# A change to a kernel

A Trainium2 kernel in raw Bass. Each change is traced through the code before it is run; then its result is given, and at the end why.

## The inputs

From the reference program:

~~~python
kernel_name = 'mk_xattn_ffn_d1_seqx_r4_8e6f6d'
~~~

The reference program's inputs, by name, type and shape:

~~~text
x: float32 [2, 1024, 256]
ctx_1024: float32 [2, 77, 256]
L0_xattn_W: float32 [256, 256]
L0_xattn_b: float32 [256]
L0_ffn_wf: float32 [256, 256]
L0_ffn_uf: float32 [256, 256]
L0_ffn_bf: float32 [256]
L0_ffn_wi: float32 [256, 256]
L0_ffn_ui: float32 [256, 256]
L0_ffn_bi: float32 [256]
L0_ffn_wc: float32 [256, 256]
L0_ffn_uc: float32 [256, 256]
L0_ffn_bc: float32 [256]
L0_ffn_wo: float32 [256, 256]
L0_ffn_uo: float32 [256, 256]
L0_ffn_bo: float32 [256]
L0_ffn_in_c: float32 [256]
~~~

## The kernel

This version passes the check below. Lines that stand in the diff are not repeated here, as marked.

~~~python
from contextlib import ExitStack
import concourse.bass as bass
from concourse import mybir
F32 = mybir.dt.float32
F32R = mybir.dt.float32r
ALU = mybir.AluOpType
ACT = mybir.ActivationFunctionType
AX = mybir.AxisListType
P = 128
STEPS, ROWS, D = 2, 1024, 256
KEYS = 77
KC = D // P
GROUPS = 2
SLAB = ROWS // GROUPS
TILES = SLAB // P
SLABS = GROUPS * STEPS
# ... lines 17 to 22 stand in the diff
    with ExitStack() as ctx:
        def sb(name, shape, dt=F32):
            return ctx.enter_context(nc.sbuf_tensor(name, shape, dt))
        def psum(name):
            return ctx.enter_context(nc.psum_tensor(name, [P, 512], F32))
        def sem(name):
            return ctx.enter_context(nc.semaphore(name))
        X = sb("X", [P, SLABS, TILES, D])
        XT = sb("XT", [P, 2, KC, SLAB])
        CW = sb("CW", [P, KC, D + STEPS * KEYS])
        W = sb("W", [P, KC, HEAD + 1, D])
# ... lines 34 to 47 stand in the diff
        T_T = sb("T_T", [P, KC, STEPS * KEYS])
        Tc_T = sb("Tc_T", [P, KC, STEPS * KEYS])
        T_rows = sb("T_rows", [KEYS, STEPS, D])
        bias0 = sb("bias0", [P, GATES * KC])
        bias1 = sb("bias1", [P, GATES * KC])
        bias_u = sb("bias_u", [P, GATES * KC])
        st1 = sb("st1", [P, SLABS, TILES, 6])
        mv1 = sb("mv1", [P, SLABS, TILES, 2])
        ve1 = sb("ve1", [P, SLABS, TILES])
        rstd1 = sb("rstd1", [P, SLABS, TILES])
        st2 = sb("st2", [P, SLABS, TILES, 6])
        mv2 = sb("mv2", [P, SLABS, TILES, 2])
        ve2 = sb("ve2", [P, SLABS, TILES])
        rstd2 = sb("rstd2", [P, SLABS, TILES])
        row_max = sb("row_max", [P, SLABS, TILES])
        exp_bias = sb("exp_bias", [P, SLABS, TILES])
        row_sum = sb("row_sum", [P, SLABS, TILES])
        row_rec = sb("row_rec", [P, SLABS, TILES])
        probs = sb("probs", [P, SLABS, TILES, KEYS])
        probs_n = sb("probs_n", [P, SLABS, TILES, KEYS])
        probs_T = sb("probs_T", [KEYS, 2, SLAB])
        H = sb("H", [P, 2, TILES, D])
        HT_hi = sb("HT_hi", [P, SLABS, KC, SLAB], F32R)
        HT_lo = sb("HT_lo", [P, SLABS, KC, SLAB], F32R)
        gate = sb("gate", [P, GATES, KC, SLAB])
        keep = sb("keep", [P, KC, SLAB])
        add = sb("add", [P, KC, SLAB])
# ... lines 75 to 86 stand in the diff
        stored = [sem(f"stored{j}") for j in range(TILES)]
# ... lines 88 to 101 stand in the diff
        s_trows = sem("s_trows")
        s_tc = sem("s_tc")
        s_trc = sem("s_trc")
        s_bps = sem("s_bps")
        s_bu = sem("s_bu")
        s_bias = sem("s_bias")
        s_st1, s_mv1, s_ve1, s_rstd1 = (sem(n) for n in ("s_st1", "s_mv1", "s_ve1", "s_rstd1"))
        s_scores = sem("s_scores")
        s_max = sem("s_max")
        s_ebias = sem("s_ebias")
        s_exp = sem("s_exp")
        s_rec = sem("s_rec")
        s_pn = sem("s_pn")
        s_pT = sem("s_pT")
        s_pTc = sem("s_pTc")
        s_att = sem("s_att")
        s_x1 = sem("s_x1")
        s_st2, s_mv2, s_ve2, s_rstd2 = (sem(n) for n in ("s_st2", "s_mv2", "s_ve2", "s_rstd2"))
        s_h = sem("s_h")
        s_hT = sem("s_hT")
        s_hhi = sem("s_hhi")
        s_hlo = sem("s_hlo")
        s_ring = sem("s_ring")
        s_act = sem("s_act")
        s_keep = sem("s_keep")
        s_add = sem("s_add")
# ... lines 128 to 133 stand in the diff
        def gate_of(i):
            return i // GATES, i % GATES
        block = ctx.enter_context(nc.Block())
        @block.sync
        def _(sp):
            sp.dma_start(CW[:], ctx_w).then_inc(l_cw, 16)
            sp.dma_start(vec[:], vecs).then_inc(l_vec, 16)
            def load_slab(s):
                if s >= 2:
                    sp.wait_ge(s_scores, s - 1)
                sp.dma_start(XT[:, s % 2], xT[:, s]).then_inc(l_xT[s], 16)
                g, t = s // STEPS, s % STEPS
# ... lines 146 to 159 stand in the diff
                    sp.wait_ge(s_y, g * TILES + j + 1)
                    rows = out[:, g * SLAB:(g + 1) * SLAB, :].rearrange("t (p j) d -> p j t d", j=TILES)
                    sp.dma_start(rows[:, j], X[:, STEPS * g:STEPS * (g + 1), j]).then_inc(stored[j], 16)
            for j in range(TILES):
# ... lines 164 to 179 stand in the diff
                pool.wait_ge(s_ve1, s + 1)
                nc.gpsimd.tensor_tensor(rstd1[:, s], ve1[:, s], neg_half[:], ALU.pow).then_inc(s_rstd1, 1)
            def deviation2(s):
                pool.wait_ge(s_mv2, TILES * (s + 1))
# ... lines 184 to 209 stand in the diff
            nc.scalar.activation(warm[:], warm[:], ACT.Exp).then_inc(s_warm, 1)
            def exponentials(s):
                act.wait_ge(s_ebias, s + 1)
                for j in range(TILES):
                    e = nc.scalar.activation(probs[:, s, j], p_scores[:, j * KEYS:(j + 1) * KEYS], ACT.Exp,
                                             bias=exp_bias[:, s, j:j + 1], scale=rstd1[:, s, j:j + 1],
                                             accum_out=row_sum[:, s, j:j + 1])
                    e.then_inc(s_exp, 1)
            def probs_T_copy(s):
                act.wait_ge(s_pT, s + 1)
                if s >= 2:
                    act.wait_ge(s_att, 2 * (s - 1))
                nc.scalar.copy(probs_T[:, s % 2], p_probsT[0:KEYS, :]).then_inc(s_pTc, 1)
            def h_hi(s):
                for k in range(KC):
                    act.wait_ge(s_hT, KC * s + k + 1)
                    nc.scalar.copy(HT_hi[:, s, k], p_slab[k][:]).then_inc(s_hhi, 1)
            def gate_tanh(g, t, i):
                n = first["gates", g, t] + i
                oc, q = gate_of(i)
                act.wait_ge(s_ring, n + 1)
                if (t, i) == (0, 0):
                    act.wait_ge(s_bias, 4)
                if (g, t) != (0, 0):
                    act.wait_ge(s_keep, 4 * g + 2 * t + oc - 1)
                    act.wait_ge(s_add, 4 * g + 2 * t + oc - 1)
                bias = (bias0, bias1)[t]
                c = q * KC + oc
                nc.scalar.activation(gate[:, q, oc], p_ring[n % RING][:], ACT.Tanh, bias=bias[:, c:c + 1],
                                     scale=1.0 if q == 2 else 0.5).then_inc(s_act, 1)
            def c_hi(g, t, oc):
                act.wait_ge(s_c, 4 * g + 2 * t + oc + 1)
# ... lines 242 to 279 stand in the diff
            gate_tanh(0, 1, 0)
            exponentials(3)
# ... lines 282 to 291 stand in the diff
                gate_tanh(1, 0, i)
            h_hi(3)
            for i in range(3, 5):
                gate_tanh(1, 0, i)
            c_hi(1, 0, 0)
            gate_tanh(1, 0, 5)
            c_hi(1, 0, 1)
            for j in range(TILES):
                head_tanh(0, j)
            for i in range(5):
                gate_tanh(1, 1, i)
            c_hi(1, 1, 0)
            gate_tanh(1, 1, 5)
            c_hi(1, 1, 1)
            for j in range(TILES):
                head_tanh(1, j)
# ... lines 308 to 313 stand in the diff
                    nc.vector.bn_stats(st1[:, s, j], X[:, s, j]).then_inc(s_st1, 1)
                for j in range(TILES):
                    dve.wait_ge(s_st1, TILES * s + j + 1)
                    nc.vector.bn_aggr(mv1[:, s, j], st1[:, s, j]).then_inc(s_mv1, 1)
            def score_max(s):
                dve.wait_ge(s_scores, s + 1)
                nc.vector.tensor_reduce(row_max[:, s], p_scores[:, 0:TILES * KEYS].rearrange("p (j k) -> p j k", j=TILES),
                                        AX.X, ALU.max).then_inc(s_max, 1)
                dve.wait_ge(s_max, s + 1)
                dve.wait_ge(s_rstd1, s + 1)
                nc.vector.scalar_tensor_tensor(exp_bias[:, s], row_max[:, s], -1.0, rstd1[:, s], ALU.mult,
                                               ALU.mult).then_inc(s_ebias, 1)
            def normalise(s):
                dve.wait_ge(s_exp, TILES * (s + 1))
                nc.vector.reciprocal(row_rec[:, s], row_sum[:, s]).then_inc(s_rec, 1)
                dve.wait_ge(s_rec, s + 1)
                rec = row_rec[:, s].unsqueeze(2).to_broadcast([P, TILES, KEYS])
                nc.vector.tensor_tensor(probs_n[:, s], probs[:, s], rec, ALU.mult).then_inc(s_pn, 1)
            def residual(s):
# ... lines 333 to 339 stand in the diff
                    nc.vector.bn_stats(st2[:, s, j], X[:, s, j]).then_inc(s_st2, 1)
                for j in range(TILES):
                    dve.wait_ge(s_st2, TILES * s + j + 1)
                    nc.vector.bn_aggr(mv2[:, s, j], st2[:, s, j]).then_inc(s_mv2, 1)
            def layernorm(s):
                dve.wait_ge(s_rstd2, s + 1)
                if s >= 2:
                    dve.wait_ge(s_hT, KC * (s - 1))
                for j in range(TILES):
                    nc.vector.tensor_scalar(H[:, s % 2, j], X[:, s, j], mv2[:, s, j, 0:1], rstd2[:, s, j:j + 1],
                                            ALU.subtract, ALU.mult).then_inc(s_h, 1)
            def h_lo(s):
                for k in range(KC):
                    dve.wait_ge(s_hhi, KC * s + k + 1)
                    nc.vector.tensor_tensor(HT_lo[:, s, k], p_slab[k][:], HT_hi[:, s, k].bitcast(F32),
                                            ALU.subtract).then_inc(s_hlo, 1)
            def state(g, t, oc):
                n = first["gates", g, t] + GATES * oc
                done = 4 * g + 2 * t + oc
                dve.wait_ge(s_act, n + 1)
                if done >= 2:
                    dve.wait_ge(s_c, done - 1)
                if t == 0:
                    nc.vector.tensor_scalar(keep[:, oc], gate[:, 0, oc], 1.0, vec[:, V_C0 + oc:V_C0 + oc + 1],
                                            ALU.add, ALU.mult).then_inc(s_keep, 1)
                else:
                    nc.vector.scalar_tensor_tensor(keep[:, oc], gate[:, 0, oc], 1.0, C[:, 0, oc],
                                                   ALU.add, ALU.mult).then_inc(s_keep, 1)
                dve.wait_ge(s_act, n + GATES)
                nc.vector.scalar_tensor_tensor(add[:, oc], gate[:, 1, oc], 1.0, gate[:, 2, oc],
                                               ALU.add, ALU.mult).then_inc(s_add, 1)
                dve.wait_ge(s_keep, done + 1)
# ... lines 372 to 386 stand in the diff
            dve.wait_ge(l_vec, 16)
            for oc in range(KC):
                nc.vector.tensor_scalar(T_T[:, oc], p_scores[:, oc * 256:oc * 256 + STEPS * KEYS],
                                        vec[:, V_ATTN + oc:V_ATTN + oc + 1], None, ALU.add).then_inc(s_tT, 1)
            stats1(0)
            dve.wait_ge(s_tmean, 1)
            for oc in range(KC):
                nc.vector.tensor_tensor(Tc_T[:, oc], T_T[:, oc], p_probsT[:, 0:STEPS * KEYS],
                                        ALU.subtract).then_inc(s_tc, 1)
# ... lines 396 to 430 stand in the diff
            normalise(3)
            state(0, 1, 0)
            residual(3)
            c_lo(0, 1, 0)
            state(0, 1, 1)
            c_lo(0, 1, 1)
# ... lines 437 to 453 stand in the diff
            def scores(s):
                t = s % STEPS
                pe.wait_ge(l_xT[s], 16)
                pe.wait_ge(s_tc, KC)
                if s >= 1:
                    pe.wait_ge(s_exp, TILES * s)
                for j in range(TILES):
                    for k in range(KC):
                        last = mm(p_scores[:, j * KEYS:(j + 1) * KEYS], XT[:, s % 2, k, j * P:(j + 1) * P],
                                  Tc_T[:, k, t * KEYS:(t + 1) * KEYS], start=(k == 0), stop=(k == KC - 1))
                last.then_inc(s_scores, 1)
            def probs_turn(s):
                pe.wait_ge(s_pn, s + 1)
                if s >= 1:
                    pe.wait_ge(s_pTc, s)
                for j in range(TILES):
                    last = nc.tensor.transpose(p_probsT[0:KEYS, j * P:(j + 1) * P], probs_n[:, s, j], ident[:])
                last.then_inc(s_pT, 1)
            def attend(s):
# ... lines 473 to 487 stand in the diff
                                                   ident[:])
# ... lines 489 to 494 stand in the diff
                s = STEPS * g + t
# ... lines 496 to 505 stand in the diff
                                  (HT_hi, HT_lo)[b][:, s, k], start=(k == 0 and a == b),
                                  stop=(t == 0 and k == KC - 1 and a == 1))
                if t == 0:
                    last.then_inc(s_ring, 1)
            def gate_u(g, i):
                oc, q = gate_of(i)
                n = first["gates", g, 1] + i
                if g == 0 and i == 0:
                    pe.wait_ge(s_ulo, KC)
                for k in range(KC):
                    if i == 0:
                        pe.wait_ge(s_clo, 4 * g + k + 1)
                    for a, b in split3(k):
                        last = mm(p_ring[n % RING][:], (U_hi, U_lo)[a][:, k, q, oc * P:(oc + 1) * P],
                                  (C_hi, C_lo)[b][:, 0, k], start=False, stop=(k == KC - 1 and a == 1))
# ... lines 521 to 555 stand in the diff
            last.then_inc(s_tmean, 1)
            pe.wait_ge(s_ident, 1)
            for t in range(STEPS):
                for oc in range(KC):
                    last = nc.tensor.transpose(p_slab[0][0:KEYS, t * D + oc * P:t * D + (oc + 1) * P],
                                               T_T[:, oc, t * KEYS:(t + 1) * KEYS], ident[:])
# ... lines 562 to 597 stand in the diff
            gate_u(0, 2)
            gate_w(0, 1, 5)
            probs_turn(3)
            gate_u(0, 3)
            attend(3)
            gate_u(0, 4)
            gate_u(0, 5)
            for i in range(3):
                gate_w(1, 0, i)
            h_turn(3)
            for i in range(3, 6):
                gate_w(1, 0, i)
            for g in range(GROUPS):
                if g == 1:
                    for i in range(4):
                        gate_w(1, 1, i)
                    gate_u(1, 0)
                    gate_u(1, 1)
                    gate_w(1, 1, 4)
                    gate_u(1, 2)
# ... lines 618 to 631 stand in the diff
    from concourse.bass_utils import run_bass_kernel_spmd
    def rows(name):
        return np.asarray(inputs[name])
    def chunks(a):
        return a.reshape(KC, P, -1).transpose(1, 0, 2)
    x = rows("x")
    xT = x.reshape(STEPS, GROUPS, P, TILES, KC, P).transpose(5, 1, 0, 4, 3, 2).reshape(P, SLABS, KC, SLAB)
    ctx_w = np.concatenate([chunks(rows("L0_xattn_W").T), chunks(rows("ctx_1024").reshape(-1, D).T)], axis=2)
    wT = np.stack([chunks(rows("L0_ffn_" + n).T) for n in ("wf", "wi", "wc", "wo")], axis=2)
    uT = np.stack([chunks(rows("L0_ffn_" + n).T) for n in ("uf", "ui", "uc", "uo")], axis=2)
    vecs = np.concatenate([rows(n).reshape(KC, P).T for n in
                           ("L0_ffn_bf", "L0_ffn_bi", "L0_ffn_bc", "L0_xattn_b", "L0_ffn_in_c")], axis=1)
    arrays = {"x": x, "xT": xT, "ctx_w": ctx_w, "wT": wT, "uT": uT, "vecs": vecs,
              "bo": rows("L0_ffn_bo").reshape(1, D)}
    arrays = {n: np.ascontiguousarray(a) for n, a in arrays.items()}
    nc = bacc.Bacc("TRN2", target_bir_lowering=False, num_devices=1)
    aps = {n: nc.dram_tensor(n, a.shape, F32, kind="ExternalInput").ap() for n, a in arrays.items()}
    out = nc.dram_tensor("out", x.shape, F32, kind="ExternalOutput").ap()
    build(nc, out=out, **aps)
    r = run_bass_kernel_spmd(nc, [arrays], core_ids=[0])
    return r.results[0]["out"]
~~~

## The check

Each version is built for the chip and then run in the instruction-level simulator with its race detector on. The run must end, and the outputs must be finite and agree with the reference within bounds. A version can fail by a data race, a semaphore race, a deadlock, NaN or inf, wrong values, a read of memory that it has not written, or a refusal by the build. The simulator fills memory that was never written with NaN and refuses most reads of bytes that still belong to an earlier tile. The race detector takes semaphore waits and drains, with what follows from them, as order. Queue order serves between TensorE's matmuls and transposes, except in the row-tile case below; on another engine it does not order a compute instruction's write after an earlier compute instruction's read, whatever the distance. It also counts as data races, when nothing orders them, two engines on one PSUM bank and 32-partition quadrant, reads included; two matmuls from different row tiles of one tiling mode into one bank and quadrant; and two Pool instructions in which different Q7 cores both read or both write the same 16 partitions, the cores being counted from each operand's start partition. A wait on an engine's compute instruction covers its earlier compute instructions. Most reads of SBUF or PSUM bytes last written under another tensor's name are refused, padding included.

## Change 1, to the kernel above

~~~diff
--- before.py
+++ after.py
@@ -17,6 +17,7 @@
 EPS = 1e-5
 GATES = 3
 HEAD = 3
+WARM = 9
 RING = 4
 V_GATE, V_ATTN, V_C0, V_COUNT = 0, GATES * KC, GATES * KC + KC, GATES * KC + 2 * KC
 def build(nc, x, xT, ctx_w, wT, uT, vecs, bo, out):
@@ -34,14 +35,10 @@
         U = sb("U", [P, KC, HEAD + 1, D])
         W_hi = sb("W_hi", [P, KC, HEAD + 1, D], F32R)
         W_lo = sb("W_lo", [P, KC, HEAD + 1, D], F32R)
-        U_half = sb("U_half", [P, KC, HEAD + 1, D])
         U_hi = sb("U_hi", [P, KC, HEAD + 1, D], F32R)
         U_lo = sb("U_lo", [P, KC, HEAD + 1, D], F32R)
         vec = sb("vec", [P, V_COUNT])
-        bo_rows = sb("bo_rows", [33, STEPS * D])
-        bo_hilo = sb("bo_hilo", [33, STEPS * D], F32R)
-        ones_f = sb("ones_f", [33, P])
-        ones_r = sb("ones_r", [33, P], F32R)
+        bo_all = sb("bo_all", [P, D])
         ident = sb("ident", [P, P])
         mean_w = sb("mean_w", [P, P])
         neg_half = sb("neg_half", [P, TILES])
@@ -75,12 +72,16 @@
         C = sb("C", [P, 2, KC, SLAB])
         C_hi = sb("C_hi", [P, 2, KC, SLAB], F32R)
         C_lo = sb("C_lo", [P, 2, KC, SLAB], F32R)
+        head_c = sb("head_c", [P, TILES, D])
         head = sb("head", [P, TILES, STEPS, D])
         warm = sb("warm", [P, 1])
         p_scores = psum("p_scores")
         p_probsT = psum("p_probsT")
         p_slab = [psum(f"p_slab{k}") for k in range(2)]
         p_ring = [psum(f"p_ring{k}") for k in range(RING)]
+        p_head_c = [p_scores, p_probsT, *p_slab]
+        def p_att(s):
+            return p_ring[2:4] if s == 1 else p_slab
         l_cw, l_vec, l_bo, l_w, l_u = (sem(n) for n in ("l_cw", "l_vec", "l_bo", "l_w", "l_u"))
         l_x = [sem(f"l_x{s}") for s in range(SLABS)]
         l_xT = [sem(f"l_xT{s}") for s in range(SLABS)]
@@ -88,14 +89,12 @@
         s_warm = sem("s_warm")
         s_zero = sem("s_zero")
         s_ident = sem("s_ident")
-        s_ones = sem("s_ones")
+        s_half = sem("s_half")
+        s_mean = sem("s_mean")
         s_whi = sem("s_whi")
         s_wlo = sem("s_wlo")
-        s_uhalf = sem("s_uhalf")
         s_uhi = sem("s_uhi")
         s_ulo = sem("s_ulo")
-        s_bohi = sem("s_bohi")
-        s_bolo = sem("s_bolo")
         s_tps = sem("s_tps")
         s_tT = sem("s_tT")
         s_tmean = sem("s_tmean")
@@ -128,6 +127,10 @@
         s_c = sem("s_c")
         s_chi = sem("s_chi")
         s_clo = sem("s_clo")
+        s_hc = sem("s_hc")
+        s_hcb = sem("s_hcb")
+        s_pre = sem("s_pre")
+        s_tanh = sem("s_tanh")
         s_y = sem("s_y")
         first = {("gates", 0, 0): 0, ("gates", 0, 1): 6, ("gates", 1, 0): 12, ("head", 0): 18,
                  ("gates", 1, 1): 22, ("head", 1): 28}
@@ -146,14 +149,11 @@
                 rows = x[t, g * SLAB:(g + 1) * SLAB, :].rearrange("(p j) d -> p j d", j=TILES)
                 sp.dma_start(X[:, s], rows).then_inc(l_x[s], 16)
             load_slab(0)
+            load_slab(1)
             sp.dma_start(W[:], wT).then_inc(l_w, 16)
-            load_slab(1)
             sp.dma_start(U[:], uT).then_inc(l_u, 16)
-            sp.wait_ge(s_zero, 1)
-            for t in range(STEPS):
-                for p in (0, 32):
-                    sp.dma_start(bo_rows[p:p + 1, t * D:(t + 1) * D], bo).then_inc(l_bo, 16)
             load_slab(2)
+            sp.dma_start(bo_all[:], bo.to_broadcast([P, D])).then_inc(l_bo, 16)
             load_slab(3)
             for g in range(GROUPS):
                 for j in range(TILES):
@@ -164,16 +164,12 @@
                 sp.wait_ge(stored[j], 16 * GROUPS)
         @block.gpsimd
         def _(pool):
-            nc.gpsimd.memset(bo_rows[:], 0.0).then_inc(s_zero, 1)
-            nc.gpsimd.memset(mean_w[:], 1.0 / D).then_inc(s_ones, 1)
             nc.gpsimd.memset(ident[:], 0.0).then_inc(s_zero, 1)
-            pool.wait_ge(s_zero, 2)
+            pool.wait_ge(s_zero, 1)
             nc.gpsimd.affine_select(out=ident[:], in_=ident[:], compare_op=ALU.not_equal, fill=1.0, base=0,
                                     pattern=[[-1, P]], channel_multiplier=1).then_inc(s_ident, 1)
-            nc.gpsimd.memset(neg_half[:], -0.5).then_inc(s_ones, 1)
-            nc.gpsimd.memset(ones_f[:], 1.0).then_inc(s_ones, 1)
-            pool.wait_ge(s_ones, 3)
-            nc.gpsimd.tensor_copy(ones_r[:], ones_f[:]).then_inc(s_ones, 1)
+            nc.gpsimd.memset(neg_half[:], -0.5).then_inc(s_half, 1)
+            pool.wait_ge(s_half, 1)
             def deviation1(s):
                 pool.wait_ge(s_mv1, TILES * (s + 1))
                 nc.gpsimd.tensor_scalar(ve1[:, s], mv1[:, s, :, 1], EPS, 1.0, ALU.add, ALU.mult).then_inc(s_ve1, 1)
@@ -184,26 +180,24 @@
                 nc.gpsimd.tensor_scalar(ve2[:, s], mv2[:, s, :, 1], EPS, 1.0, ALU.add, ALU.mult).then_inc(s_ve2, 1)
                 pool.wait_ge(s_ve2, s + 1)
                 nc.gpsimd.tensor_tensor(rstd2[:, s], ve2[:, s], neg_half[:], ALU.pow).then_inc(s_rstd2, 1)
-            deviation1(0)
-            deviation1(1)
-            for k in range(KC):
+            def w_lo(k):
                 pool.wait_ge(s_whi, k + 1)
                 nc.gpsimd.tensor_tensor(W_lo[:, k], W[:, k], W_hi[:, k].bitcast(F32), ALU.subtract).then_inc(s_wlo, 1)
+            def u_lo(k):
+                pool.wait_ge(s_uhi, k + 1)
+                nc.gpsimd.tensor_tensor(U_lo[:, k], U[:, k], U_hi[:, k].bitcast(F32), ALU.subtract).then_inc(s_ulo, 1)
+            deviation1(0)
+            w_lo(0)
+            deviation1(1)
+            w_lo(1)
             deviation2(0)
-            pool.wait_ge(l_u, 16)
-            for k in range(KC):
-                nc.gpsimd.tensor_scalar(U_half[:, k], U[:, k], 0.5, 1.0, ALU.mult, ALU.mult).then_inc(s_uhalf, 1)
-            for k in range(KC):
-                pool.wait_ge(s_uhi, k + 1)
-                pool.wait_ge(s_uhalf, k + 1)
-                nc.gpsimd.tensor_tensor(U_lo[:, k], U_half[:, k], U_hi[:, k].bitcast(F32),
-                                        ALU.subtract).then_inc(s_ulo, 1)
-                if k == 0:
-                    deviation2(1)
-            for s in range(2, SLABS):
-                deviation1(s)
-            for s in range(2, SLABS):
-                deviation2(s)
+            deviation1(2)
+            u_lo(0)
+            deviation2(1)
+            u_lo(1)
+            deviation1(3)
+            deviation2(2)
+            deviation2(3)
         @block.scalar
         def _(act):
             act.wait_ge(s_warm, 1)
@@ -242,38 +236,36 @@
                 if g == 1 and t == 0:
                     act.wait_ge(s_ring, 12)
                 if g == 1 and t == 1:
-                    act.wait_ge(s_ring, 22)
-                nc.scalar.copy(C_hi[:, t, oc], C[:, t, oc]).then_inc(s_chi, 1)
+                    act.wait_ge(s_hc, TILES)
+                nc.scalar.mul(C_hi[:, t, oc], C[:, t, oc], 0.5).then_inc(s_chi, 1)
             def head_tanh(g, j):
-                n = first["head", g] + j
-                act.wait_ge(s_ring, n + 1)
-                if g == 1:
-                    act.wait_ge(s_y, j + 1)
-                nc.scalar.activation(head[:, j].rearrange("p t d -> p (t d)"), p_ring[n % RING][:],
-                                     ACT.Tanh).then_inc(s_act, 1)
+                act.wait_ge(s_pre, TILES * g + j + 1)
+                nc.scalar.activation(head[:, j], head[:, j], ACT.Tanh).then_inc(s_tanh, 1)
+            def w_hi(k):
+                act.wait_ge(l_w, 16)
+                nc.scalar.copy(W_hi[:, k], W[:, k]).then_inc(s_whi, 1)
+            def u_hi(k):
+                act.wait_ge(l_u, 16)
+                nc.scalar.copy(U_hi[:, k], U[:, k]).then_inc(s_uhi, 1)
             act.wait_ge(s_trows, 1)
             nc.scalar.copy(T_rows[:], p_slab[0][0:KEYS, :].rearrange("p (t d) -> p t d", t=STEPS)).then_inc(s_trc, 1)
             exponentials(0)
-            act.wait_ge(l_w, 16)
-            nc.scalar.copy(W_hi[:, 0], W[:, 0]).then_inc(s_whi, 1)
+            w_hi(0)
             probs_T_copy(0)
-            nc.scalar.copy(W_hi[:, 1], W[:, 1]).then_inc(s_whi, 1)
+            w_hi(1)
             exponentials(1)
+            u_hi(0)
             probs_T_copy(1)
-            act.wait_ge(l_u, 16)
-            nc.scalar.mul(U_hi[:, 0], U[:, 0], 0.5).then_inc(s_uhi, 1)
+            u_hi(1)
             h_hi(0)
-            nc.scalar.mul(U_hi[:, 1], U[:, 1], 0.5).then_inc(s_uhi, 1)
-            act.wait_ge(l_bo, 16 * 4)
-            nc.scalar.copy(bo_hilo[:], bo_rows[:]).then_inc(s_bohi, 1)
             gate_tanh(0, 0, 0)
+            exponentials(2)
             gate_tanh(0, 0, 1)
-            exponentials(2)
+            h_hi(1)
             gate_tanh(0, 0, 2)
             gate_tanh(0, 0, 3)
-            h_hi(1)
+            probs_T_copy(2)
             c_hi(0, 0, 0)
-            probs_T_copy(2)
             gate_tanh(0, 0, 4)
             gate_tanh(0, 0, 5)
             c_hi(0, 0, 1)
@@ -282,10 +274,10 @@
             gate_tanh(0, 1, 1)
             h_hi(2)
             gate_tanh(0, 1, 2)
+            gate_tanh(0, 1, 3)
             probs_T_copy(3)
-            gate_tanh(0, 1, 3)
+            c_hi(0, 1, 0)
             gate_tanh(0, 1, 4)
-            c_hi(0, 1, 0)
             gate_tanh(0, 1, 5)
             c_hi(0, 1, 1)
             for i in range(3):
@@ -308,6 +300,7 @@
         @block.vector
         def _(dve):
             nc.vector.memset(warm[:], 0.0).then_inc(s_warm, 1)
+            nc.vector.memset(mean_w[:], 1.0 / D).then_inc(s_mean, 1)
             def stats1(s):
                 dve.wait_ge(l_x[s], 16)
                 for j in range(TILES):
@@ -333,7 +326,7 @@
                 for i in range(2):
                     dve.wait_ge(s_att, 2 * s + i + 1)
                     nc.vector.scalar_tensor_tensor(X[:, s, 2 * i:2 * i + 2],
-                                                   p_slab[i][:].rearrange("p (j d) -> p j d", j=2), 0.0,
+                                                   p_att(s)[i][:].rearrange("p (j d) -> p j d", j=2), 0.0,
                                                    X[:, s, 2 * i:2 * i + 2], ALU.max, ALU.add).then_inc(s_x1, 1)
                 for j in range(TILES):
                     dve.wait_ge(s_x1, 2 * s + j // 2 + 1)
@@ -372,15 +365,30 @@
                 dve.wait_ge(s_add, done + 1)
                 if g == 1:
                     dve.wait_ge(s_clo, 2 * t + oc + 1)
-                    dve.wait_ge(s_chi, 2 * t + oc + 1)
                 nc.vector.scalar_tensor_tensor(C[:, t, oc], keep[:, oc], (1.0, 0.5)[t], add[:, oc],
                                                ALU.mult, ALU.add).then_inc(s_c, 1)
             def c_lo(g, t, oc):
                 dve.wait_ge(s_chi, 4 * g + 2 * t + oc + 1)
-                nc.vector.tensor_tensor(C_lo[:, t, oc], C[:, t, oc], C_hi[:, t, oc].bitcast(F32),
-                                        ALU.subtract).then_inc(s_clo, 1)
+                nc.vector.scalar_tensor_tensor(C_lo[:, t, oc], C[:, t, oc], 0.5, C_hi[:, t, oc].bitcast(F32),
+                                               ALU.mult, ALU.subtract).then_inc(s_clo, 1)
+            def head_bias(g, j):
+                if (g, j) == (0, 0):
+                    dve.wait_ge(l_bo, 16)
+                dve.wait_ge(s_hc, TILES * g + j + 1)
+                if g == 1:
+                    dve.wait_ge(s_pre, j + 1)
+                nc.vector.tensor_tensor(head_c[:, j], p_head_c[j][:, 0:D], bo_all[:], ALU.add).then_inc(s_hcb, 1)
+            def head_sum(g, j):
+                n = first["head", g] + j
+                dve.wait_ge(s_ring, n + 1)
+                dve.wait_ge(s_hcb, TILES * g + j + 1)
+                if g == 1:
+                    dve.wait_ge(s_y, j + 1)
+                c = head_c[:, j].unsqueeze(1).to_broadcast([P, STEPS, D])
+                nc.vector.tensor_tensor(head[:, j], p_ring[n % RING][:].rearrange("p (t d) -> p t d", t=STEPS), c,
+                                        ALU.add).then_inc(s_pre, 1)
             def output(g, j):
-                dve.wait_ge(s_act, first["head", g] + j + 1)
+                dve.wait_ge(s_tanh, TILES * g + j + 1)
                 x1 = X[:, STEPS * g:STEPS * (g + 1), j]
                 nc.vector.tensor_tensor(x1, head[:, j], x1, ALU.add).then_inc(s_y, 1)
             dve.wait_ge(s_tps, 1)
@@ -396,35 +404,31 @@
             score_max(0)
             stats1(1)
             normalise(0)
+            residual(0)
             score_max(1)
-            residual(0)
+            stats1(2)
+            layernorm(0)
             normalise(1)
-            layernorm(0)
             n = 2 * KC
-            dve.wait_ge(s_bps, 1)
-            nc.vector.tensor_tensor(bias_u[:], p_ring[3][:, 0:GATES * KC], vec[:, 0:GATES * KC], ALU.add).then_inc(s_bu, 1)
             nc.vector.tensor_scalar(bias1[:, 0:n], vec[:, 0:n], 0.5, None, ALU.mult).then_inc(s_bias, 1)
             nc.vector.tensor_copy(bias1[:, n:], vec[:, n:n + KC]).then_inc(s_bias, 1)
+            dve.wait_ge(s_bps, 1)
+            nc.vector.tensor_tensor(bias_u[:], p_ring[1][:, 0:GATES * KC], vec[:, 0:GATES * KC], ALU.add).then_inc(s_bu, 1)
             dve.wait_ge(s_bu, 1)
             nc.vector.tensor_scalar(bias0[:, 0:n], bias_u[:, 0:n], 0.5, None, ALU.mult).then_inc(s_bias, 1)
             nc.vector.tensor_copy(bias0[:, n:], bias_u[:, n:]).then_inc(s_bias, 1)
             h_lo(0)
             residual(1)
-            score_max_ready = 2
-            stats1(2)
+            score_max(2)
             layernorm(1)
-            score_max(score_max_ready)
+            normalise(2)
+            stats1(3)
+            h_lo(1)
             state(0, 0, 0)
-            normalise(2)
-            h_lo(1)
+            c_lo(0, 0, 0)
+            residual(2)
             state(0, 0, 1)
-            c_lo(0, 0, 0)
             c_lo(0, 0, 1)
-            dve.wait_ge(s_bohi, 1)
-            nc.vector.tensor_tensor(bo_hilo[32:33, :], bo_rows[32:33, :], bo_hilo[32:33, :].bitcast(F32),
-                                    ALU.subtract).then_inc(s_bolo, 1)
-            residual(2)
-            stats1(3)
             layernorm(2)
             score_max(3)
             h_lo(2)
@@ -437,17 +441,21 @@
             layernorm(3)
             state(1, 0, 0)
             h_lo(3)
+            c_lo(1, 0, 0)
             state(1, 0, 1)
-            c_lo(1, 0, 0)
             c_lo(1, 0, 1)
-            for j in range(TILES):
-                output(0, j)
-            state(1, 1, 0)
-            c_lo(1, 1, 0)
-            state(1, 1, 1)
-            c_lo(1, 1, 1)
-            for j in range(TILES):
-                output(1, j)
+            for g in range(GROUPS):
+                if g == 1:
+                    for oc in range(KC):
+                        state(1, 1, oc)
+                        c_lo(1, 1, oc)
+                head_bias(g, 0)
+                head_sum(g, 0)
+                for j in range(1, TILES):
+                    head_bias(g, j)
+                    head_sum(g, j)
+                    output(g, j - 1)
+                output(g, TILES - 1)
         @block.tensor
         def _(pe):
             mm = nc.tensor.matmul
@@ -473,15 +481,17 @@
                 pe.wait_ge(s_pTc, s + 1)
                 if s == 0:
                     pe.wait_ge(s_trc, 1)
-                if s >= 1:
+                if s >= 2:
                     pe.wait_ge(s_hlo, KC * s)
                 for j in range(TILES):
-                    a = mm(p_slab[j // 2][:, (j % 2) * D:(j % 2 + 1) * D], probs_T[:, s % 2, j * P:(j + 1) * P],
+                    a = mm(p_att(s)[j // 2][:, (j % 2) * D:(j % 2 + 1) * D], probs_T[:, s % 2, j * P:(j + 1) * P],
                            T_rows[:, s % STEPS], start=True, stop=True)
                     if j % 2:
                         a.then_inc(s_att, 1)
             def h_turn(s):
                 pe.wait_ge(s_h, TILES * (s + 1))
+                if s == 1:
+                    pe.wait_ge(s_hlo, KC)
                 for k in range(KC):
                     for j in range(TILES):
                         last = nc.tensor.transpose(p_slab[k][:, j * P:(j + 1) * P], H[:, s % 2, j, k * P:(k + 1) * P],
@@ -489,6 +499,13 @@
                     last.then_inc(s_hT, 1)
             def split3(k):
                 return ((0, 0), (0, 1), (1, 0))
+            def wait_bank(n):
+                m = n - RING
+                before = [first["head", g] for g in range(GROUPS) if first["head", g] <= m]
+                if before and m < before[-1] + TILES:
+                    pe.wait_ge(s_pre, TILES * (len(before) - 1) + m - before[-1] + 1)
+                elif m >= 0:
+                    pe.wait_ge(s_act, m + 1 - TILES * len(before))
             def gate_w(g, t, i):
                 oc, q = gate_of(i)
                 n = first["gates", g, t] + i
@@ -496,10 +513,11 @@
                 pe.wait_ge(s_hlo, KC * (s + 1))
                 if n == 0:
                     pe.wait_ge(s_wlo, KC)
-                if n == 3:
-                    pe.wait_ge(s_bias, 4)
-                if n >= RING:
-                    pe.wait_ge(s_act, n - RING + 1)
+                if n == 1:
+                    pe.wait_ge(s_bu, 1)
+                if n in (2, 3):
+                    pe.wait_ge(s_x1, 4)
+                wait_bank(n)
                 for k in range(KC):
                     for a, b in split3(k):
                         last = mm(p_ring[n % RING][:], (W_hi, W_lo)[a][:, k, q, oc * P:(oc + 1) * P],
@@ -521,35 +539,47 @@
                 last.then_inc(s_ring, 1)
             def head_w(g, j):
                 n = first["head", g] + j
-                if g == 0 and j == 0:
-                    pe.wait_ge(s_bolo, 1)
-                    pe.wait_ge(s_ones, 4)
-                pe.wait_ge(s_act, n - RING + 1)
-                mm(p_ring[n % RING][:], ones_r[:], bo_hilo[:], start=True, stop=False, skip_group_check=True)
+                wait_bank(n)
                 for t in range(STEPS):
                     for k in range(KC):
                         for a, b in split3(k):
-                            mm(p_ring[n % RING][:, t * D:(t + 1) * D],
-                               (HT_hi, HT_lo)[a][:, STEPS * g + t, k, j * P:(j + 1) * P],
-                               (W_hi, W_lo)[b][:, k, HEAD], start=False, stop=False, skip_group_check=True)
-            def head_c(g, j):
-                n = first["head", g] + j
+                            last = mm(p_ring[n % RING][:, t * D:(t + 1) * D],
+                                      (HT_hi, HT_lo)[a][:, STEPS * g + t, k, j * P:(j + 1) * P],
+                                      (W_hi, W_lo)[b][:, k, HEAD], start=(k == 0 and a == b),
+                                      stop=(k == KC - 1 and a == 1))
+                last.then_inc(s_ring, 1)
+            def head_c_part(g, j):
+                if g == 0:
+                    pe.wait_ge(*((s_exp, TILES * SLABS), (s_pTc, SLABS), (s_hlo, KC * SLABS), (s_hlo, KC * SLABS))[j])
+                else:
+                    pe.wait_ge(s_hcb, j + 1)
                 for k in range(KC):
                     if j == 0:
                         pe.wait_ge(s_clo, 4 * g + 2 + k + 1)
                     for a, b in split3(k):
-                        u = (U_hi, U_lo)[b][:, k, HEAD].unsqueeze(1).to_broadcast([P, STEPS, D])
-                        last = mm(p_ring[n % RING][:].rearrange("p (t d) -> p t d", t=STEPS),
-                                  (C_hi, C_lo)[a][:, 1, k, j * P:(j + 1) * P], u, start=False,
-                                  stop=(k == KC - 1 and a == 1), skip_group_check=True)
-                last.then_inc(s_ring, 1)
+                        last = mm(p_head_c[j][:, 0:D], (C_hi, C_lo)[a][:, 1, k, j * P:(j + 1) * P],
+                                  (U_hi, U_lo)[b][:, k, HEAD], start=(k == 0 and a == b),
+                                  stop=(k == KC - 1 and a == 1))
+                last.then_inc(s_hc, 1)
+            def u_c0():
+                pe.wait_ge(l_u, 16)
+                pe.wait_ge(l_vec, 16)
+                for q in range(GATES):
+                    for oc in range(KC):
+                        c = q * KC + oc
+                        for k in range(KC):
+                            last = mm(p_ring[1][:, c:c + 1], U[:, k, q, oc * P:(oc + 1) * P],
+                                      vec[:, V_C0 + k:V_C0 + k + 1], start=(k == 0), stop=(k == KC - 1))
+                last.then_inc(s_bps, 1)
+            pe.wait_ge(s_mean, 1)
+            for _ in range(WARM):
+                mm(p_ring[0][:, 0:P], mean_w[:], mean_w[:], start=True, stop=True)
             pe.wait_ge(l_cw, 16)
             for oc in range(KC):
                 for k in range(KC):
                     last = mm(p_scores[:, oc * 256:oc * 256 + STEPS * KEYS], CW[:, k, oc * P:(oc + 1) * P],
                               CW[:, k, D:D + STEPS * KEYS], start=(k == 0), stop=(k == KC - 1))
             last.then_inc(s_tps, 1)
-            pe.wait_ge(s_ones, 1)
             pe.wait_ge(s_tT, KC)
             for oc in range(KC):
                 last = mm(p_probsT[:, 0:STEPS * KEYS], mean_w[:], T_T[:, oc], start=(oc == 0), stop=(oc == KC - 1))
@@ -562,36 +592,26 @@
             last.then_inc(s_trows, 1)
             scores(0)
             probs_turn(0)
+            attend(0)
             scores(1)
-            attend(0)
-            pe.wait_ge(l_u, 16)
-            pe.wait_ge(l_vec, 16)
-            for q in range(GATES):
-                for oc in range(KC):
-                    c = q * KC + oc
-                    for k in range(KC):
-                        last = mm(p_ring[3][:, c:c + 1], U[:, k, q, oc * P:(oc + 1) * P],
-                                  vec[:, V_C0 + k:V_C0 + k + 1], start=(k == 0), stop=(k == KC - 1))
-            last.then_inc(s_bps, 1)
+            u_c0()
             probs_turn(1)
+            attend(1)
+            scores(2)
             h_turn(0)
             gate_w(0, 0, 0)
-            attend(1)
             gate_w(0, 0, 1)
-            scores(2)
+            h_turn(1)
             gate_w(0, 0, 2)
             gate_w(0, 0, 3)
-            h_turn(1)
+            probs_turn(2)
             gate_w(0, 0, 4)
-            probs_turn(2)
+            attend(2)
             gate_w(0, 0, 5)
-            for i in range(2):
+            for i in range(4):
                 gate_w(0, 1, i)
-            attend(2)
-            for i in range(2, 4):
-                gate_w(0, 1, i)
+            scores(3)
             gate_u(0, 0)
-            scores(3)
             gate_u(0, 1)
             gate_w(0, 1, 4)
             h_turn(2)
@@ -618,14 +638,10 @@
                     gate_w(1, 1, 5)
                     for i in range(3, 6):
                         gate_u(1, i)
-                head_w(g, 0)
-                head_w(g, 1)
-                head_c(g, 0)
-                head_w(g, 2)
-                head_c(g, 1)
-                head_w(g, 3)
-                head_c(g, 2)
-                head_c(g, 3)
+                for j in range(TILES):
+                    head_w(g, j)
+                for j in range(TILES):
+                    head_c_part(g, j)
 def kernel(**inputs):
     import numpy as np
     import concourse.bacc as bacc
~~~

### Trace

1. The hunks in order.
 - Constant `WARM = 9`.
 - SBUF: `U_half`, `bo_rows`, `bo_hilo`, `ones_f` and `ones_r` go; `bo_all` [128,256] and `head_c` [128,4,256] come.
 - PSUM names: `p_head_c` = scores, probsT, slab0, slab1; `p_att(1)` = ring banks 2 and 3.
 - Semaphores: `s_ones`, `s_uhalf`, `s_bohi` and `s_bolo` go; `s_half`, `s_mean`, `s_hc`, `s_hcb`, `s_pre` and `s_tanh` come.
 - SP: load order, one broadcast load of `bo`.
 - Pool: setup trimmed; `w_lo` and `u_lo` interleaved with the deviations.
 - ACT: `U_hi` unscaled, `C_hi` scaled by 0.5; `head_tanh` in place on `head`, now incrementing `s_tanh`; reordering.
 - DVE: `mean_w` memset; `residual` reads `p_att`; a `s_chi` wait dropped from `state`; `c_lo` scaled; `head_bias` and `head_sum` new; reordering.
 - PE: `attend`, `h_turn`, `wait_bank`, `gate_w`, `head_w`, `head_c_part`, `u_c0`, the warm matmuls and the order.

2. Space: per partition `U_half` frees 2·4·256·4 = 8192 bytes, while `head_c` takes 4096 and `bo_all` 1024. SBUF shrinks. No PSUM tensor is added.

3. Setup. Is `mean_w` written before the warm matmuls? DVE memset increments `s_mean`, and PE does `pe.wait_ge(s_mean, 1)` first. `ident`: the memset brings `s_zero` to 1 and the select waits for 1. `neg_half` is guarded by `s_half` ≥ 1 on Pool. `bo_all` is loaded by one DMA, `l_bo` 16, and `head_bias(0, 0)` waits for 16. These close.

4. `p_att(1)` in ring banks 2 and 3. `attend(1)` writes them, `residual(1)` reads them and raises `s_x1` to 4. `gate_w` at n = 2 and 3 does `pe.wait_ge(s_x1, 4)`. `u_c0` uses bank 1; `bias_u` reads it with `s_bu`, and n = 1 waits for `s_bu` ≥ 1. Bank 0 holds only warm output, overwritten by the same engine in queue order. No conflict there.

5. The slabs. `attend(0)` waits `s_trc`; `h_turn(0)` waits `s_h` ≥ 4, later on DVE than `residual(0)`'s reads. `h_turn(1)` waits `s_hlo` ≥ 2, and `h_lo` waits for `s_hhi`, so both readers of slab 0's transposes are finished. `attend(2)` waits `s_hlo` ≥ 4. Covered.

6. Scaling. Formerly U was halved; now U is whole and C halved: `C_hi` = 0.5·C, `C_lo` = 0.5·C − `C_hi`. The products with U keep the same value, HEAD column included. The dropped `s_chi` wait in `state` for g = 1: `s_clo` ≥ 2t+oc+1 remains, and `c_lo` itself waited for the matching `s_chi`, so ACT's read is covered.

7. `head_w` starts at k = 0, (0,0), for each t. The second start clears the bank's written-bits as the Trainium skill's PSUM page states, but the t = 0 group has ended by then and its data stays. `head_c_part` for g = 0 waits `s_exp` 16, `s_pTc` 4 and `s_hlo` 8, the last readers of the four banks; for g = 1 it waits `s_hcb` j+1. Sound.

8. `wait_bank` by number. n = 18: m = 14, no head yet, `s_act` ≥ 15. n = 22: m = 18, `s_pre` ≥ 1. n = 26: m = 22, `s_act` ≥ 22+1−4 = 19. n = 31: m = 27, `s_act` ≥ 24. So this function counts `s_act` without the four head turns, which suits the new `head_tanh`, since `s_act` is now raised only by `gate_tanh`: 6 per (g,t), 24 in all.

9. Do the other waits on `s_act` use the same count? `output` was moved to `s_tanh`. The `state` function stands in the unchanged text, apart from the dropped `s_chi` line:
 `n = first["gates", g, t] + GATES * oc`, `dve.wait_ge(s_act, n + 1)`, then `dve.wait_ge(s_act, n + GATES)`.
 The diff's context still shows `("gates", 1, 1): 22`.
 First trip, (0,0,0): n = 0, waits 1 and 3, met by three tanhs. Middle, (1,0,1): n = 15, waits 16 and 18; 18 tanhs have been issued by then. Last pair, (1,1,0): n = 22, waits 23 and 25. (1,1,1): n = 25, waits 26 and 28.

10. Can `s_act` reach 25? Before the change the four `head_tanh(0, j)` raised it from 18 to 22, so gates 22 to 24 gave 25. Now those four raise `s_tanh`. After gates(1,0) `s_act` is 18; ACT then runs `gate_tanh(1, 1, i)` for i = 0 to 4, reaching at most 23, and next `c_hi(1, 1, 0)`, which does `act.wait_ge(s_c, 4 * g + 2 * t + oc + 1)` = 7. `s_c` gets its seventh increment only from `state(1,1,0)`, which stands at `s_act` ≥ 25. Even with the sixth tanh the total would be 24. DVE waits for a value that no instruction supplies, and ACT waits for DVE. `oc`'s second trip would need 28, also out of reach.

11. Does any left-out line raise `s_act`? The `gate_tanh` and `head_tanh` bodies are printed, and the changed order of calls adds no other incrementer; the ACT listing's remaining left-out lines are shown in the diff. The `state` waits are printed too. The count stands.

12. Remaining places. `head_sum` waits `s_ring`, `s_hcb` and, for g = 1, `s_y` before rewriting `head`; `head_bias` for g = 1 waits `s_pre` before rewriting `head_c`. `c_hi(1,1,·)` waits `s_hc` ≥ 4, reached by g = 0's head parts, and does not itself block. DVE reaches g = 1 after g = 0's outputs, whose inputs all arrive. No unordered access appears on the way.

13. Weighing: the accesses before the second group's second step are ordered, space is ample, and the operands are of kinds already legal here. One fault is certain on every schedule: `state(1,1,0)` still counts the head's turns in `s_act` while the head's tanhs no longer count there. The forecast is a hang with DVE at `s_act` ≥ 25 and ACT at `s_c` ≥ 7.

Verdict before the run: it deadlocks (chance of passing: 3 in 100).

### Result

The version deadlocked.

~~~text
DeadlockException: Deadlock detected!
simulate(): machine quiescent with 30 timeline(s) still parked — deadlock:
  core 0 I-1245: parked on SemWait { wait: SyncWait { sync_type: semaphore, id: 158, ant_name: Some("s_act"), wait_mode: sem_ge_imm, wait_value: Some(24), wait_reg: None }, receive_overhead_ns: 29 }
  core 0 I-1301: parked on SemWait { wait: SyncWait { sync_type: semaphore, id: 96, ant_name: Some("barrier_Pool_Activation_PE_DVE_SP_gather"), wait_mode: sem_ge_imm, wait_value: Some(4), wait_reg: None }, receive_overhead_ns: 8 }
  core 0 I-301: parked on SemWait { wait: SyncWait { sync_type: semaphore, id: 161, ant_name: Some("s_c"), wait_mode: sem_ge_imm, wait_value: Some(7), wait_reg: None }, receive_overhead_ns: 4 }
  core 0 I-635: parked on SemWait { wait: SyncWait { sync_type: semaphore, id: 158, ant_name: Some("s_act"), wait_mode: sem_ge_imm, wait_value: Some(25), wait_reg: None }, receive_overhead_ns: 7 }
  core 0 I-638: parked on DeviceAcquir
~~~

## Trying a fix

Step 10 found it. I-635 at `s_act` 25 is DVE in `state(1,1,0)`; I-301 at `s_c` 7 is ACT in `c_hi(1, 1, 0)`; I-1245 at `s_act` 24 is PE in `wait_bank(31)`, correctly counted. The message is cut at I-638. `state` must count gate turns alone.

~~~diff
--- before.py
+++ after.py
@@ -348,5 +348,5 @@
                                             ALU.subtract).then_inc(s_hlo, 1)
             def state(g, t, oc):
-                n = first["gates", g, t] + GATES * oc
+                n = GATES * (4 * g + 2 * t + oc)
                 done = 4 * g + 2 * t + oc
                 dve.wait_ge(s_act, n + 1)
~~~

The new base equals the old one up to n = 15. For `state(1,1,0)` it gives waits of 19 and 21, below the 23 that ACT has reached; for `state(1,1,1)` 22 and 24, met by the sixth tanh. That tanh also frees PE at 24. The second group's head then runs for the first time; its guards `s_pre`, `s_hcb`, `s_y` and `s_clo` appear complete. A hidden race or a numerical error remains the smaller risk. Chance of passing: 88 in 100.

The patched version passed the check.

The run confirms the cause and the patch under this check; the patched version was not run on a chip. The patch cures the fault: `state` now asks for 19 and 21, then 22 and 24, counts that `gate_tanh` supplies. The waits still cover the gate tanhs that each operation reads. No overlap and no part of the change is given up, and no printed wait on `s_act` needs further mending. The second group's head did not run wholly for the first time with the patch: in the failing run PE had already issued `head_w(1, 0)` to `head_w(1, 2)` before it parked in `wait_bank(31)`, and only the rest of that head was new.

## Why change 1 failed

The rule that decides the case is that a wait for a count no instruction supplies never ends; it comes from the code and the message. Before the change `head_tanh` itself incremented `s_act`, so the numbers in `first`, head turns included, were also the right counts for `state`. A chip would hang too: the Trainium skill's hang page names unsatisfiable semaphore waits as a cause.

The trace in hindsight. Steps 9 and 10 decided it, and their counts hold, as do step 8's.

Step 12 is false where it says that `c_hi(1,1,·)` "does not itself block": `c_hi(1, 1, 0)` is the owner of the parked `s_c` wait, as step 10 itself had it. Its later `s_hc` wait, which ACT did not reach in the failing run, is the one that would be met.

The patched version confirms that correcting the `state` counts suffices under this check, and that the banks, scaling and buffers of steps 2 to 7, untouched by the repair, pass it.

To carry over. When a change moves some increments of a shared counting semaphore to a new one, recompute every remaining wait on the old one, including those in functions whose numbering still includes the moved turns.
